# A change to a kernel

A Trainium2 kernel in raw Bass. Each change is traced through the code before it is run; then its result is given, and at the end why.

## The inputs

From the reference program:

~~~python
kernel_name = 'mk_vit_tower_d2_tok_img1024_r4_0c822b'
~~~

The reference program's inputs, by name, type and shape:

~~~text
x: float32 [32, 3, 96, 96]
L0_tok_W: float32 [768, 256]
L0_tok_b: float32 [256]
L0_tok_cls_token: float32 [1, 1, 256]
L0_tok_pos_embedding: float32 [1, 37, 256]
L0_tok_gamma: float32 [256]
L0_tok_beta: float32 [256]
L0_attn_time_maa_x: float32 [1, 1, 256]
L0_attn_time_maa_w: float32 [1, 1, 256]
L0_attn_time_maa_k: float32 [1, 1, 256]
L0_attn_time_maa_v: float32 [1, 1, 256]
L0_attn_time_maa_r: float32 [1, 1, 256]
L0_attn_time_maa_w1: float32 [256, 128]
L0_attn_time_maa_w2: float32 [4, 32, 256]
L0_attn_time_decay: float32 [1, 1, 256]
L0_attn_time_decay_w1: float32 [256, 64]
L0_attn_time_decay_w2: float32 [64, 256]
L0_attn_time_faaaa: float32 [16, 16]
L0_attn_W_r: float32 [256, 256]
L0_attn_W_k: float32 [256, 256]
L0_attn_W_v: float32 [256, 256]
L0_attn_W_o: float32 [256, 256]
L0_attn_ln_g: float32 [256]
L0_attn_ln_b: float32 [256]
L0_ffn_router_w: float32 [8, 256]
L0_ffn_w1: float32 [8, 1024, 256]
L0_ffn_w2: float32 [8, 256, 1024]
L0_ffn_expert_scale: float32 [8]
L1_attn_Wq: float32 [256, 512]
L1_attn_Wkv: float32 [256, 1024]
L1_attn_Wout: float32 [512, 256]
L1_attn_lambda_q1: float32 [32]
L1_attn_lambda_k1: float32 [32]
L1_attn_lambda_q2: float32 [32]
L1_attn_lambda_k2: float32 [32]
L1_attn_gamma: float32 [64]
L1_ffn_router_weight: float32 [32, 256]
L1_ffn_e_score_bias: float32 [32]
L1_ffn_gate_up_proj: float32 [32, 256, 256]
L1_ffn_down_proj: float32 [32, 256, 128]
L1_ffn_shared_gate_w: float32 [256, 256]
L1_ffn_shared_up_w: float32 [256, 256]
L1_ffn_shared_down_w: float32 [256, 256]
~~~

## The kernel

This version passes the check below. Parts that the changes do not touch are left out, as marked.

~~~python
import concourse.bass as bass
from concourse import mybir
from contextlib import ExitStack
F32 = mybir.dt.float32
F32R = mybir.dt.float32r
BF16 = mybir.dt.bfloat16
ALU = mybir.AluOpType
ACT = mybir.ActivationFunctionType
AX = mybir.AxisListType
P = 128
IMAGES, SEQ, C = 32, 37, 256
PATCHES = SEQ - 1
TOK = IMAGES * SEQ
KH = C // P
CH_IMAGES = 8
CH = CH_IMAGES * SEQ
CHUNKS = IMAGES // CH_IMAGES
STREAMS = CHUNKS
# ... lines 19 to 21 left out
LN_EPS = 1e-5
GT = 74
TILES = TOK // GT
# ... lines 25 to 31 stand in the diff
    ["tok_b", "cls", "tok_gamma", "tok_beta", "maa_x", "maa_w", "maa_k", "maa_v", "maa_r",
     "decay", "faaaa", "ln_g", "ln_b"])}
class Shared:
    pass
class Norm:
    def __init__(self, sem, name):
        self.mean_ready, self.centred, self.squared = sem(f"{name}_mean"), sem(f"{name}_centred"), sem(f"{name}_squared")
        self.var_ready, self.std_ready = sem(f"{name}_var"), sem(f"{name}_std")
        self.rstd_ready, self.normed = sem(f"{name}_rstd"), sem(f"{name}_normed")
# ... lines 41 to 44 left out
        self.top, self.take = sb("top", [GT, TILES, 8]), sb("take", [GT, TILES, 8])
# ... lines 46 to 48 left out
class Link:
    def __init__(self, eng, sem, it=0, per=0):
        self.eng, self.sem, self.base, self.n, self.per = eng, sem, it * per, 0, per
    def __call__(self, ins):
        self.n += 1
        ins.then_inc(self.sem, 1)
        self.eng.wait_ge(self.sem, self.base + self.n)
    def close(self):
        assert not self.per or self.n == self.per, (self.n, self.per)
def wait_alone(c, eng, sem, value):
    eng.wait_ge(sem, value)
    eng.sem_inc(c.passed, 1)
def over_halves(ap, k=KH):
    return ap.unsqueeze(1).to_broadcast([ap.shape[0], k, ap.shape[1]])
def norm_mean_pe(pe, c, nm, s, halves):
    for k in range(KH):
        last = pe.matmul(c.stat[s], c.mean_w[:, :], halves[k], start=(k == 0), stop=(k == KH - 1))
    last.then_inc(nm.mean_ready, 1)
def norm_var_pe(pe, c, nm, s, n):
    pe.wait_ge(nm.squared, n)
    for k in range(KH):
        last = pe.matmul(c.stat[s], c.mean_w[:, :], c.sq[s][:, k, :], start=(k == 0), stop=(k == KH - 1))
    last.then_inc(nm.var_ready, 1)
def norm_centre_dve(dve, c, nm, s, n, src):
    dve.wait_ge(nm.mean_ready, n)
    dve.tensor_tensor(c.xc[s][:, :, :], src, over_halves(c.stat[s]), ALU.subtract).then_inc(nm.centred, 1)
def norm_square_act(act, c, nm, s, n):
    act.wait_ge(nm.centred, n)
    act.activation(c.sq[s][:, :, :], c.xc[s][:, :, :], ACT.Square).then_inc(nm.squared, 1)
def norm_std_act(act, c, nm, s, n):
    act.wait_ge(nm.var_ready, n)
    act.activation(c.std[s][:, :], c.stat[s], ACT.Sqrt, bias=c.eps[:, :]).then_inc(nm.std_ready, 1)
def norm_scale_dve(dve, c, nm, s, n, out):
    dve.wait_ge(nm.std_ready, n)
    dve.reciprocal(c.rstd[s][:, :], c.std[s][:, :]).then_inc(nm.rstd_ready, 1)
    dve.wait_ge(nm.rstd_ready, n)
    dve.tensor_tensor(out, c.xc[s][:, :, :], over_halves(c.rstd[s][:, :]), ALU.mult).then_inc(nm.normed, 1)
def setup_stream_buffers(ctx, nc, c, tag):
    sb = lambda name, shape, dt=F32: ctx.enter_context(nc.sbuf_tensor(f"{tag}_{name}", shape, dt))
    c.xc = [sb(f"xc{s}", [P, KH, CH]) for s in range(STREAMS)]
    c.sq = [sb(f"sq{s}", [P, KH, CH]) for s in range(STREAMS)]
    c.std = [sb(f"std{s}", [P, CH]) for s in range(STREAMS)]
    c.rstd = [sb(f"rstd{s}", [P, CH]) for s in range(STREAMS)]
    c.ps = [ctx.enter_context(nc.psum_tensor(f"{tag}_ps{s}", [P, 2, 512], F32)) for s in range(STREAMS)]
    c.stat = [c.ps[s][:, 0, 0:CH] for s in range(STREAMS)]
def phase_tokens(nc, c):
    with ExitStack() as ctx:
        sb = lambda name, shape, dt=F32: ctx.enter_context(nc.sbuf_tensor(name, shape, dt))
        setup_stream_buffers(ctx, nc, c, "tk")
        S2 = range(STREAMS)
# ... lines 99 to 102 left out
        xn = [sb(f"xn{s}", [P, KH, CH]) for s in S2]
# ... lines 104 to 116 left out
        sem = c.sem
# ... lines 118 to 123 left out
        mix_ready, mix_applied, xf_ready, proj_ready, evacuated = (
            sem("mix_ready"), sem("mix_applied"), sem("xf_ready"), sem("proj_ready"), sem("evacuated"))
# ... lines 126 to 329 left out
def phase_scan(nc, c):
    SPAN = 2 * CH
    AHEAD = 3
    with ExitStack() as ctx:
        sb = lambda name, shape, dt=F32: ctx.enter_context(nc.sbuf_tensor(name, shape, dt))
        sem = c.sem
# ... lines 336 to 340 left out
        py = ctx.enter_context(nc.psum_tensor("py", [P, 2, 512], F32))
        v_out, kv_ready, scanned, rs_ready, summed, y_done = (
            sem("v_out"), sem("kv_ready"), sem("scanned"), sem("rs_ready"), sem("summed"), sem("y_done"))
# ... lines 344 to 346 left out
        with nc.Block() as block:
# ... lines 348 to 398 left out
            def _(pool):
                pool.dma_start(sel[:, :, :], c.dram["sel"]).then_inc(sel_ready, 16)
                pool.memset(rs[0][:, :], 0.0).then_inc(rs_ready, 1)
                pool.memset(rs[1][:, :], 0.0).then_inc(rs_ready, 1)
                pool.wait_ge(rs_ready, 2)
                with pool.Fori(0, HALVES) as i:
                    for j in range(HS):
                        pool.wait_ge(scanned, i * HS + j + 1)
                        wait_alone(c, pool, summed, i * HS + j + 1)
                        im = lambda t: t[:, :].rearrange("p (b t) -> p b t", t=SEQ)
                        rv = flat(c.r)[:, bass.ds(i * SPAN, SPAN)].rearrange("p (b t) -> p b t", t=SEQ)
                        pool.tensor_tensor(im(rs[j % 2])[:, :, 1:SEQ], im(state[j % 2])[:, :, 0:SEQ - 1], rv[:, :, 1:SEQ],
                                           ALU.mult).then_inc(rs_ready, 1)
def gate_weights_dve(dve, act_sems, c, r, experts, top, logits):
    exp_in, exp_out = act_sems
    E, T = experts, TILES
    link = Link(dve, r.step)
    two = top == 2
    ex = lambda ap: ap.unsqueeze(2).to_broadcast([GT, T, E])
# ... lines 418 to 430 left out
        last = dve.max(r.top[:, t, :], chosen_from[:, t, 0:E])
# ... lines 432 to 434 left out
        last = dve.match_replace(r.rest[:, t, 0:E + 8], r.take[:, t, :], chosen_from[:, t, 0:E + 8], PICKED)
# ... lines 436 to 455 left out
    dve.tensor_tensor(part(2), r.a[:, :, 0:E], part(1), ALU.subtract).then_inc(r.parts_ready, 1)
def phase_route(nc, c, tag, experts, top, rwkv_out):
    S2 = range(STREAMS)
    E = experts
    with ExitStack() as ctx:
        sb = lambda name, shape, dt=F32: ctx.enter_context(nc.sbuf_tensor(f"{tag}_{name}", shape, dt))
# ... lines 462 to 472 stand in the diff
        init = sem("init")
        router = c.router0 if top == 2 else c.router1
        exps = 2 if top == 2 else 1
        HT = TILES // 2
        turned_rows = [c.ps[1 + half][0:3 * EROWS, 1, :].bitcast(BF16)[:, 0:HT * GT] for half in range(2)]
        with nc.Block() as block:
            @block.sync
            def _(sp):
                sp.dma_start(ident[:, :], c.dram["ident"][0:GT, 0:GT]).then_inc(c.ident_loaded, 16)
            @block.tensor
            def _(pe):
                pe.wait_ge(c.ident_loaded, 16 * (1 if rwkv_out else 2))
                pe.wait_ge(c.late_loaded, c.late_count[tag] * 16)
                n = [s + 1 for s in S2]
                at = [slice(s * CH, (s + 1) * CH) for s in S2]
                if rwkv_out:
# ... lines 489 to 492 left out
                    for s in S2:
                        pe.wait_ge(y_affine, n[s])
                        for m in range(KH):
                            for k in range(KH):
# ... lines 497 to 505 stand in the diff
                for s in S2:
                    pe.wait_ge(nx.normed, n[s])
                    for t in range(CH // GT):
# ... lines 509 to 514 left out
                for t in range(TILES):
                    pe.transpose(turned_rows[t // HT][:, (t % HT) * GT:(t % HT + 1) * GT], r.parts[:, t, :], ident[:, :]) \
                        .then_inc(turned, 1)
            @block.vector
            def _(dve):
# ... lines 520 to 526 left out
                dve.wait_ge(c.late_loaded, c.late_count[tag] * 16)
                n = [s + 1 for s in S2]
                at = [slice(s * CH, (s + 1) * CH) for s in S2]
                if rwkv_out:
# ... lines 531 to 534 left out
                    for s in S2:
                        dve.wait_ge(ny.normed, n[s])
                        for k in range(KH):
# ... lines 538 to 550 stand in the diff
                dve.wait_ge(logits_ready, 1)
                gate_weights_dve(dve, (exp_in, exp_out), c, r, E, top,
                                 c.ps[0][0:GT, 1, 0:TILES * E].rearrange("p (t e) -> p t e", e=E))
# ... lines 554 to 559 stand in the diff
                    for s in S2:
                        norm_std_act(act, c, nm, s, n[s])
                for i in range(exps):
                    act.wait_ge(exp_in, i + 1)
                    act.activation(r.e[:, :, 0:E], r.a[:, :, 0:E], ACT.Exp).then_inc(exp_out, 1)
                for half in range(2):
                    act.wait_ge(turned, (half + 1) * HT)
                    act.activation(c.gates[:, half * HT * GT:(half + 1) * HT * GT], turned_rows[half], ACT.Copy).then_inc(rows_done, 1)
                act.wait_ge(rows_done, 2)
            @block.gpsimd
            def _(pool):
                n = [s + 1 for s in S2]
                at = [slice(s * CH, (s + 1) * CH) for s in S2]
                for s in S2:
                    pool.wait_ge(nx.normed, n[s])
                    pool.tensor_copy(c.hi[:, :, at[s]], xn[s][:, :, :]).then_inc(hi_done, 1)
                    pool.wait_ge(hi_done, n[s])
                    pool.tensor_tensor(c.lo[:, :, at[s]], xn[s][:, :, :],
                                       c.hi[:, :, at[s]].bitcast(F32), ALU.subtract).then_inc(lo_done, 1)
def phase_experts(nc, c, tag, units, gated, weights, after=None):
    UP, DOWN = 4, 2 if gated else 4
    WIDTH = KH * UP * P + DOWN * C
    EXP = 2 if gated else 1
    with ExitStack() as ctx:
        sb = lambda name, shape, dt=F32: ctx.enter_context(nc.sbuf_tensor(f"{tag}_{name}", shape, dt))
        sem = lambda name: c.sem(f"{tag}_{name}")
# ... lines 586 to 594 left out
        pu = [ctx.enter_context(nc.psum_tensor(f"{tag}_pu{j}", [P, 512], F32)) for j in range(UP)]
        pg = [ctx.enter_context(nc.psum_tensor(f"{tag}_pg{j}", [P, 512], F32)) for j in range(2)]
        pd = ctx.enter_context(nc.psum_tensor(f"{tag}_pd", [P, 2, 512], F32))
        loaded = [sem(f"w_loaded{b}") for b in range(2)]
# ... lines 599 to 614 left out
        with nc.Block() as block:
# ... lines 616 to 693 left out
            def _(act):
# ... lines 695 to 707 left out
            def _(dve):
# ... lines 709 to 715 left out
                def weigh(i, ch):
# ... lines 717 to 735 left out
                    dve.tensor_tensor(hlo[q][:, :, :], hid[q][:, :, :], hhi[q][:, :, :].bitcast(F32), ALU.subtract).then_inc(hid_split, 1)
                def add(i, ch):
                    dve.wait_ge(down_out, i * CHUNKS + ch + 1)
                    hv = c.h[:, :, ch * CH:(ch + 1) * CH]
                    dve.tensor_tensor(hv, pd[:, :, 0:CH], hv, ALU.add).then_inc(added, 1)
                weigh(0, 0)
                def body(i, b, pair, more):
                    for ch in range(CHUNKS):
                        if ch + 1 < CHUNKS:
                            weigh(i, ch + 1)
                        elif more:
# ... lines 747 to 990 stand in the diff
        def _(sp):
            for k in range(KH):
                sp.dma_start(c.dram["out"][k], c.h[:, k, :]).then_inc(c.stored, 16)
            sp.wait_ge(c.stored, 16 * KH)
def tower(nc, dram, stop="all"):
    with ExitStack() as ctx:
        sb = lambda name, shape, dt=F32: ctx.enter_context(nc.sbuf_tensor(name, shape, dt))
        c = Shared()
        c.dram = dram
        c.taken = []
        def sem(name):
            s = nc.alloc_semaphore(name)
            c.taken.append(s)
            return s
        c.sem = sem
# ... lines 1006 to 1013 left out
        c.router0, c.router1 = sb("router0", [P, KH, 8]), sb("router1", [P, KH, 32])
        c.escale, c.score_bias = sb("escale", [GT, 8]), sb("score_bias", [GT, 32])
# ... lines 1016 to 1022 stand in the diff
            build(nc, c, *args)
            nc.clear_and_free_semaphores(c.taken)
            nc.all_engine_barrier()
            c.taken = []
        with ExitStack() as rwkv:
            rb = lambda name, shape, dt=F32: rwkv.enter_context(nc.sbuf_tensor(name, shape, dt))
            c.r, c.k, c.w, c.y = (rb(name, [P, KH, TOK]) for name in ("r", "k", "w", "y"))
            c.red = rb("red", [P, HS, P])
            phase(phase_tokens)
# ... lines 1032 to 1043 stand in the diff
    import numpy as np
    import concourse.bacc as bacc
    from concourse.bass_utils import run_bass_kernel_spmd
# ... lines 1047 to 1049 left out
    def rows(w):
        return w.reshape(-1, P, w.shape[1]).transpose(1, 0, 2)
    put = {}
# ... lines 1053 to 1070 left out
    same = row[:, None, None] // HS == row[None, None, :] // HS
    j = np.arange(HS)[None, :, None]
    put["sel"] = (same & (row[:, None, None] % HS == j)).astype(f)
    put["red"] = (same & (row[None, None, :] % HS == j)).astype(f)
    put["router0"] = rows(a["L0_ffn_router_w"].T)
    put["router1"] = rows(a["L1_ffn_router_weight"].T)
# ... lines 1077 to 1083 stand in the diff
    w2 = a["L0_ffn_w2"].reshape(8, C, 2, 4, P).transpose(0, 2, 4, 3, 1)
    put["moe0"] = np.concatenate([w1.reshape(16, P, -1), w2.reshape(16, P, -1)], axis=2)
    shared = np.stack([a["L1_ffn_shared_gate_w"].reshape(2, P, C), a["L1_ffn_shared_up_w"].reshape(2, P, C)], axis=1)
# ... lines 1087 to 1097 left out
    dram = {name: nc.dram_tensor(f"in_{name}", v.shape, mybir.dt.from_np(v.dtype), kind="ExternalInput").ap()
            for name, v in ((n[3:], v) for n, v in arrays.items())}
    dram["out"] = nc.dram_tensor("out", (KH, P, TOK), F32, kind="ExternalOutput").ap()
# ... lines 1101 to 1103 left out
~~~

## The check

Each version is built for the chip and then run in the instruction-level simulator with its race detector on. The run must end, and the outputs must be finite and agree with the reference within bounds. A version can fail by a data race, a semaphore race, a deadlock, NaN or inf, wrong values, a read of memory that it has not written, or a refusal by the build. The simulator fills memory that was never written with NaN and refuses most reads of bytes that still belong to an earlier tile.

## Change 1, to the kernel above

~~~diff
--- before.py
+++ after.py
@@ -25,7 +25,8 @@
 EROWS = 34
 HEADS, HD = 8, 32
 LAMBDA_INIT = 0.8 - 0.6 * 2.718281828459045 ** -0.3
-PAIRS = CH_IMAGES // 2
+PAIRS = IMAGES // 2
+CHUNK_PAIRS = CH_IMAGES // 2
 QP = 64
 PAD_LOW, PICKED = -3.0e38, -3.2e38
 VEC = {name: i for i, name in enumerate(
@@ -462,11 +463,16 @@
         sem = lambda name: c.sem(f"{tag}_{name}")
         setup_stream_buffers(ctx, nc, c, tag)
         xn = [sb(f"xn{s}", [P, KH, CH]) for s in S2]
-        yn = [sb(f"yn{s}", [P, KH, CH]) for s in S2]
+        if rwkv_out:
+            yn = [sb(f"yn{s}", [P, KH, CH]) for s in S2]
+        else:
+            oT = [sb(f"oT{s}", [P, 4, CH]) for s in S2]
         ident = sb("ident", [GT, GT], BF16)
         r = Routing(sb, sem, E)
         ny, nx = c.norm(f"{tag}_ynorm"), c.norm(f"{tag}_xnorm")
         y_affine, wo_mm, h_added = sem("y_affine"), sem("wo_mm"), sem("h_added")
+        rms_done, rms_steps, o_normed, oT_out, oT_done = (
+            sem("rms_done"), sem("rms_steps"), sem("o_normed"), sem("oT_out"), sem("oT_done"))
         hi_done, lo_done = sem("hi_done"), sem("lo_done")
         logits_ready, exp_in, exp_out, turned, rows_done = (
             sem("logits_ready"), sem("exp_in"), sem("exp_out"), sem("turned"), sem("rows_done"))
@@ -497,9 +503,29 @@
                                 last = pe.matmul(c.ps[s][:, m, 0:CH], c.w_o[:, k, m * P:(m + 1) * P], yn[s][:, k, :],
                                                  start=(k == 0), stop=(k == KH - 1))
                         last.then_inc(wo_mm, 1)
-                for s in S2:
-                    if rwkv_out:
-                        pe.wait_ge(h_added, n[s])
+                else:
+                    for half in range(2):
+                        for s in S2:
+                            if half == 0:
+                                pe.wait_ge(o_normed, n[s])
+                            else:
+                                pe.wait_ge(oT_done, n[s])
+                            for m in range(2):
+                                block = 2 * half + m
+                                for p in range(CHUNK_PAIRS):
+                                    last = pe.matmul(c.ps[s][:, m, p * GT:(p + 1) * GT],
+                                                     c.o_tok[:, s * CHUNK_PAIRS + p, block * P:(block + 1) * P],
+                                                     c.ident_f[:, :], start=True, stop=True)
+                            last.then_inc(oT_out, 1)
+                    for s in S2:
+                        pe.wait_ge(oT_done, STREAMS + n[s])
+                        for m in range(KH):
+                            for k in range(4):
+                                last = pe.matmul(c.ps[s][:, m, 0:CH], c.w_out[:, k, m * P:(m + 1) * P], oT[s][:, k, :],
+                                                 start=(k == 0), stop=(k == 3))
+                        last.then_inc(wo_mm, 1)
+                for s in S2:
+                    pe.wait_ge(h_added, n[s])
                     norm_mean_pe(pe, c, nx, s, [c.h[:, k, at[s]] for k in range(KH)])
                 for s in S2:
                     norm_var_pe(pe, c, nx, s, n[s])
@@ -538,13 +564,24 @@
                             last = dve.tensor_scalar(yn[s][:, k, :], xn[s][:, k, :], c.vcol("ln_g", k), c.vcol("ln_b", k),
                                                      ALU.mult, ALU.add)
                         last.then_inc(y_affine, 1)
-                    for s in S2:
-                        dve.wait_ge(wo_mm, n[s])
-                        hv = c.h[:, :, at[s]]
-                        dve.tensor_tensor(hv, c.ps[s][:, :, 0:CH], hv, ALU.add).then_inc(h_added, 1)
-                for s in S2:
-                    if rwkv_out:
-                        dve.wait_ge(h_added, n[s])
+                else:
+                    dve.wait_ge(rms_done, 1)
+                    dve.tensor_scalar(c.o_ms[:, :, :], c.o_ms[:, :, :], 1e-8, None, ALU.add).then_inc(rms_steps, 1)
+                    dve.wait_ge(rms_steps, 1)
+                    dve.reciprocal(c.o_ms[:, :, :], c.o_ms[:, :, :]).then_inc(rms_steps, 1)
+                    dve.wait_ge(rms_steps, 2)
+                    for s in S2:
+                        pairs = slice(s * CHUNK_PAIRS, (s + 1) * CHUNK_PAIRS)
+                        by_head = c.o_tok[:, pairs, :].rearrange("p a (h d) -> p (a h) d", d=64)
+                        rec = c.o_ms[:, pairs, :].rearrange("p a h -> p (a h)")
+                        dve.tensor_tensor(by_head, by_head, rec.unsqueeze(2).to_broadcast([GT, CHUNK_PAIRS * HEADS, 64]),
+                                          ALU.mult).then_inc(o_normed, 1)
+                for s in S2:
+                    dve.wait_ge(wo_mm, n[s])
+                    hv = c.h[:, :, at[s]]
+                    dve.tensor_tensor(hv, c.ps[s][:, :, 0:CH], hv, ALU.add).then_inc(h_added, 1)
+                for s in S2:
+                    dve.wait_ge(h_added, n[s])
                     norm_centre_dve(dve, c, nx, s, n[s], c.h[:, :, at[s]])
                 for s in S2:
                     norm_scale_dve(dve, c, nx, s, n[s], xn[s][:, :, :])
@@ -554,6 +591,12 @@
             @block.scalar
             def _(act):
                 n = [s + 1 for s in S2]
+                if not rwkv_out:
+                    act.activation(c.o_ms[:, :, :], c.o_ms[:, :, :], ACT.Sqrt, scale=1.0 / 64).then_inc(rms_done, 1)
+                    for half in range(2):
+                        for s in S2:
+                            act.wait_ge(oT_out, half * STREAMS + n[s])
+                            act.activation(oT[s][:, 2 * half:2 * half + 2, :], c.ps[s][:, :, 0:CH], ACT.Copy).then_inc(oT_done, 1)
                 for nm in ((ny, nx) if rwkv_out else (nx,)):
                     for s in S2:
                         norm_square_act(act, c, nm, s, n[s])
@@ -747,244 +790,227 @@
                             weigh(i + 1, 0)
                         add(i, ch)
                 whole(dve, body)
-def phase_attention(nc, c):
-    G = 4
+def load_attention_sp(sp, c):
+    d = c.dram
+    for dst, src in ((c.wqkv[:, :, :, :], d["wqkv"]), (c.w_out[:, :, :], d["w_out"]),
+                     (c.pair_ident[:, :], d["pair_ident"]), (c.ident_f[:, :], d["ident_f"]),
+                     (c.lam4[:, :, :].rearrange("p a d -> p (a d)"), d["lambdas"].partition_broadcast(P)),
+                     (c.gam[0:64, :], d["gamma1"]), (c.gam[64:P, :], d["gamma1"])):
+        sp.dma_start(dst, src).then_inc(c.attn_loaded, 16)
+    sp.dma_start(c.router1[:, :, :], d["router1"]).then_inc(c.late_loaded, 16)
+    sp.dma_start(c.score_bias[:, :], d["score_bias"].partition_broadcast(GT)).then_inc(c.late_loaded, 16)
+ATTN_LOADS = 7
+def phase_qkv(nc, c):
+    S2 = range(STREAMS)
     with ExitStack() as ctx:
-        sb = lambda name, shape, dt=F32: ctx.enter_context(nc.sbuf_tensor(f"at_{name}", shape, dt))
-        pb = lambda name, shape: ctx.enter_context(nc.psum_tensor(f"at_{name}", shape, F32))
-        sem = lambda name: c.sem(f"at_{name}")
-        c.xc, c.sq = [sb("xc", [P, KH, CH])], [sb("sq", [P, KH, CH])]
-        c.std, c.rstd = [sb("std", [P, CH])], [sb("rstd", [P, CH])]
-        wqkv = sb("wqkv", [P, 3, KH, 512])
-        w_out = sb("w_out", [P, G, C])
-        x64 = sb("x64", [P, KH, CH_IMAGES, QP])
-        q64 = sb("q64", [P, G, CH_IMAGES, QP])
-        kT = sb("kT", [P, G, CH])
-        v2 = sb("v2", [P, PAIRS, 512])
-        dif = [sb(f"dif{b}", [P, G, G, SEQ]) for b in range(2)]
-        ex = [sb(f"ex{b}", [P, G, G, SEQ]) for b in range(2)]
-        top = sb("top", [P, G, G])
-        den = sb("den", [P, G, G])
-        wts = [sb(f"wts{b}", [P, HEADS, 2 * QP]) for b in range(2)]
-        wT = [sb(f"wT{b}", [P, HEADS, 2 * QP]) for b in range(2)]
-        o_sq = sb("o_sq", [P, 512])
-        o_ms = sb("o_ms", [P, PAIRS, HEADS])
-        o_tok = sb("o_tok", [P, PAIRS, 512])
-        o_n = sb("o_n", [P, PAIRS, 512])
-        oT = sb("oT", [P, G, CH])
-        gam = sb("gam", [P, 1])
-        lam4 = sb("lam4", [P, 4, HD])
-        lam_t = sb("lam_t", [P, 2, HD])
-        lam_s = sb("lam_s", [P, 2])
-        neg_lam = sb("neg_lam", [P, 1])
-        ident = sb("ident", [P, P])
-        score = pb("score", [P, G, 512])
-        pu = pb("pu", [P, 2, 512])
-        pw = pb("pw", [P, 2, 512])
-        c.stat = [pw[:, 0, 0:CH]]
-        banks = [pu[:, 0, :], pu[:, 1, :], pw[:, 0, :], pw[:, 1, :]]
+        sb = lambda name, shape, dt=F32: ctx.enter_context(nc.sbuf_tensor(f"qkv_{name}", shape, dt))
+        sem = lambda name: c.sem(f"qkv_{name}")
+        setup_stream_buffers(ctx, nc, c, "qkv")
+        xn = [sb(f"xn{s}", [P, KH, CH]) for s in S2]
+        lam_t, lam_s = sb("lam_t", [P, 2, HD]), sb("lam_s", [P, 2])
         nm = c.norm("attn_norm")
-        loaded, init, link_sem = sem("loaded"), sem("init"), sem("link")
-        x_ready, qk_out, q_done, k_done, v_out, v_done = (
-            sem("x_ready"), sem("qk_out"), sem("q_done"), sem("k_done"), sem("v_out"), sem("v_done"))
-        scores_out, tops_found, topped, exp_done, wts_done, turned, wT_done = (
-            sem("scores_out"), sem("tops_found"), sem("topped"), sem("exp_done"), sem("wts_done"), sem("turned"), sem("wT_done"))
-        o_out, squared, o_copied, ms_done, rms_done, o_normed, oT_out, oT_done, proj_out, chunk_done = (
-            sem("o_out"), sem("squared"), sem("o_copied"), sem("ms_done"), sem("rms_done"), sem("o_normed"),
-            sem("oT_out"), sem("oT_done"), sem("proj_out"), sem("chunk_done"))
-        consts_ready, steps, tail_steps = sem("consts_ready"), sem("steps"), sem("tail_steps")
-        lam_ready, lam_exp = sem("lam_ready"), sem("lam_exp")
-        d = c.dram
-        LOADS = 6
+        proj_out, evacuated, link_sem, lam_ready, lam_exp, zeroed = (
+            sem("proj_out"), sem("evacuated"), sem("link"), sem("lam_ready"), sem("lam_exp"), sem("zeroed"))
+        n = [s + 1 for s in S2]
+        at = [slice(s * CH, (s + 1) * CH) for s in S2]
+        GROUPS = 6
         with nc.Block() as block:
-            @block.sync
-            def _(sp):
-                sp.dma_start(wqkv[:, :, :, :], d["wqkv"]).then_inc(loaded, 16)
-                sp.dma_start(w_out[:, :, :], d["w_out"]).then_inc(loaded, 16)
-                sp.dma_start(ident[:, :], d["ident_f"]).then_inc(loaded, 16)
-                sp.dma_start(lam4[:, :, :].rearrange("p a d -> p (a d)"), d["lambdas"].partition_broadcast(P)).then_inc(loaded, 16)
-                for half in range(2):
-                    sp.dma_start(gam[64 * half:64 * half + 64, :], d["gamma1"]).then_inc(loaded, 16)
-                sp.dma_start(c.router1[:, :, :], d["router1"]).then_inc(c.late_loaded, 16)
-                sp.dma_start(c.score_bias[:, :], d["score_bias"].partition_broadcast(GT)).then_inc(c.late_loaded, 16)
             @block.tensor
             def _(pe):
-                pe.wait_ge(loaded, LOADS * 16)
-                pe.wait_ge(consts_ready, 1)
-                with pe.Fori(0, CHUNKS) as it:
-                    n = it + 1
-                    at = it * CH
-                    pe.wait_ge(chunk_done, n)
-                    norm_mean_pe(pe, c, nm, 0, [c.h[:, k, bass.ds(at, CH)] for k in range(KH)])
-                    norm_var_pe(pe, c, nm, 0, n)
-                    pe.wait_ge(nm.normed, n)
-                    for g in range(4):
-                        if g == 2:
-                            pe.wait_ge(q_done, it * 2 + 1)
-                        if g == 3:
-                            pe.wait_ge(q_done, it * 2 + 2)
-                        for mm in range(2):
-                            m = (g % 2) * 2 + mm
+                pe.wait_ge(c.attn_loaded, ATTN_LOADS * 16)
+                for s in S2:
+                    norm_mean_pe(pe, c, nm, s, [c.h[:, k, at[s]] for k in range(KH)])
+                for s in S2:
+                    norm_var_pe(pe, c, nm, s, n[s])
+                for g in range(GROUPS):
+                    for s in S2:
+                        if g == 0:
+                            pe.wait_ge(nm.normed, n[s])
+                        else:
+                            pe.wait_ge(evacuated, (g - 1) * STREAMS + s + 1)
+                        for half in range(2):
                             for k in range(KH):
-                                last = pe.matmul(banks[(g % 2) * 2 + mm][:, 0:CH], wqkv[:, g // 2, k, m * P:(m + 1) * P],
-                                                 x64[:, k, :, 0:SEQ], start=(k == 0), stop=(k == KH - 1))
-                        last.then_inc(qk_out, 1)
-                    for p in range(PAIRS):
-                        if p % 2 == 0:
-                            pe.wait_ge(k_done, it * 2 + p // 2 + 1)
-                        for k in range(KH):
-                            last = pe.matmul(banks[p], x64[:, k, 2 * p:2 * p + 2, :].rearrange("p b t -> p (b t)"),
-                                             wqkv[:, 2, k, :], start=(k == 0), stop=(k == KH - 1))
-                        last.then_inc(v_out, 1)
-                    def scores(p):
-                        pe.wait_ge(topped, it * PAIRS + p + 1)
-                        for b in range(2):
-                            img = 2 * p + b
-                            for m in range(G):
-                                for g in range(G):
-                                    last = pe.matmul(score[QP * b:QP * b + QP, g, m * SEQ:(m + 1) * SEQ],
-                                                     q64[HD * g:HD * g + HD, m, img, :],
-                                                     kT[HD * g:HD * g + HD, m, img * SEQ:(img + 1) * SEQ],
-                                                     start=True, stop=True, tile_position=(HD * g, QP * b))
-                        last.then_inc(scores_out, 1)
-                    scores(0)
-                    pe.wait_ge(v_done, it * PAIRS + PAIRS)
-                    for p in range(PAIRS):
-                        v = it * PAIRS + p
-                        if p + 1 < PAIRS:
-                            scores(p + 1)
-                        pe.wait_ge(wts_done, v + 1)
-                        if p:
-                            pe.wait_ge(wT_done, v)
-                        for h in range(HEADS):
-                            last = pe.transpose(pu[:, h // 4, (h % 4) * P:(h % 4 + 1) * P], wts[p % 2][:, h, :], ident[:, :])
-                        last.then_inc(turned, 1)
-                        pe.wait_ge(wT_done, v + 1)
-                        if p >= 2:
-                            pe.wait_ge(o_copied, v - 1)
-                        for h in range(HEADS):
-                            hd = 2 * (h % 4) + h // 4
-                            last = pe.matmul(pw[:, p % 2, hd * 64:(hd + 1) * 64], wT[p % 2][:, h, :],
-                                             v2[:, p, hd * 64:(hd + 1) * 64], start=True, stop=True)
-                        last.then_inc(o_out, 1)
-                    for p in range(PAIRS):
-                        pe.wait_ge(o_normed, it * PAIRS + p + 1)
-                        for m in range(G):
-                            last = pe.transpose(banks[p][:, m * P:(m + 1) * P], o_n[:, p, m * P:(m + 1) * P], ident[:, :])
-                        last.then_inc(oT_out, 1)
-                    pe.wait_ge(oT_done, it * PAIRS + PAIRS)
-                    for m in range(KH):
-                        for k in range(G):
-                            last = pe.matmul(score[:, m, 0:CH], w_out[:, k, m * P:(m + 1) * P], oT[:, k, :],
-                                             start=(k == 0), stop=(k == G - 1))
-                    last.then_inc(proj_out, 1)
+                                if g < 4:
+                                    m = (g % 2) * 2 + half
+                                    last = pe.matmul(c.ps[s][:, half, 0:CH], c.wqkv[:, g // 2, k, m * P:(m + 1) * P],
+                                                     xn[s][:, k, :], start=(k == 0), stop=(k == KH - 1))
+                                else:
+                                    p = (g - 4) * 2 + half
+                                    last = pe.matmul(c.ps[s][0:GT, half, :], xn[s][:, k, p * GT:(p + 1) * GT],
+                                                     c.wqkv[:, 2, k, :], start=(k == 0), stop=(k == KH - 1))
+                        last.then_inc(proj_out, 1)
             @block.scalar
             def _(act):
+                for s in S2:
+                    norm_square_act(act, c, nm, s, n[s])
+                for s in S2:
+                    norm_std_act(act, c, nm, s, n[s])
+                for g in range(GROUPS):
+                    for s in S2:
+                        act.wait_ge(proj_out, g * STREAMS + s + 1)
+                        if g < 4:
+                            dst, src = (c.q, c.k)[g // 2][:, (g % 2) * 2:(g % 2) * 2 + 2, at[s]], c.ps[s][:, :, 0:CH]
+                        else:
+                            first = s * CHUNK_PAIRS + (g - 4) * 2
+                            dst, src = c.v[:, first:first + 2, :], c.ps[s][0:GT, :, :]
+                        act.activation(dst, src, ACT.Copy).then_inc(evacuated, 1)
                 act.wait_ge(lam_ready, 1)
                 act.activation(lam_s[:, :], lam_s[:, :], ACT.Exp).then_inc(lam_exp, 1)
-                with act.Fori(0, CHUNKS) as it:
-                    n = it + 1
-                    norm_square_act(act, c, nm, 0, n)
-                    norm_std_act(act, c, nm, 0, n)
-                    for g in range(2):
-                        act.wait_ge(qk_out, it * 4 + g + 1)
-                        for mm in range(2):
-                            last = act.activation(q64[:, 2 * g + mm, :, 0:SEQ],
-                                                  banks[2 * g + mm][:, 0:CH].rearrange("p (b t) -> p b t", t=SEQ), ACT.Copy)
-                        last.then_inc(q_done, 1)
-                    for p in range(PAIRS):
-                        act.wait_ge(v_out, it * PAIRS + p + 1)
-                        act.activation(v2[:, p, :], banks[p], ACT.Copy).then_inc(v_done, 1)
-                    for p in range(PAIRS):
-                        v = it * PAIRS + p
-                        act.wait_ge(topped, v + 2)
-                        act.activation(ex[p % 2][:, :, :, :], dif[p % 2][:, :, :, :], ACT.Exp, scale=HD ** -0.5).then_inc(exp_done, 1)
-                        act.wait_ge(turned, v + 1)
-                        act.activation(wT[p % 2][:, :, :].rearrange("p (a h) q -> p a (h q)", a=2), pu[:, :, :], ACT.Copy).then_inc(wT_done, 1)
-                        act.wait_ge(o_out, v + 1)
-                        act.activation(o_tok[:, p, :], pw[:, p % 2, :], ACT.Copy).then_inc(o_copied, 1)
-                        act.wait_ge(o_copied, v + 1)
-                        if p:
-                            act.wait_ge(ms_done, v)
-                        act.activation(o_sq[:, :], o_tok[:, p, :], ACT.Square).then_inc(squared, 1)
-                    act.wait_ge(ms_done, it * PAIRS + PAIRS)
-                    act.activation(o_ms[:, :, :], o_ms[:, :, :], ACT.Sqrt, scale=1.0 / 64).then_inc(rms_done, 1)
-                    for p in range(PAIRS):
-                        act.wait_ge(oT_out, it * PAIRS + p + 1)
-                        act.activation(oT[:, :, p * 2 * SEQ:(p + 1) * 2 * SEQ].rearrange("p m (b t) -> p m b t", t=SEQ),
-                                       banks[p].rearrange("p (m b t) -> p m b t", m=G, b=2)[:, :, :, 0:SEQ],
-                                       ACT.Copy).then_inc(oT_done, 1)
             @block.vector
             def _(dve):
+                for s in S2:
+                    norm_centre_dve(dve, c, nm, s, n[s], c.h[:, :, at[s]])
+                for s in S2:
+                    norm_scale_dve(dve, c, nm, s, n[s], xn[s][:, :, :])
+                dve.wait_ge(c.attn_loaded, ATTN_LOADS * 16)
                 link = Link(dve, link_sem)
-                for t in (x64, q64, wts[0], wts[1]):
-                    dve.memset(t[:], 0.0).then_inc(init, 1)
-                dve.sem_inc(chunk_done, 1)
-                dve.sem_inc(topped, 1)
-                dve.wait_ge(init, 4)
-                dve.wait_ge(loaded, LOADS * 16)
-                link(dve.tensor_tensor(lam_t[:, :, :], lam4[:, 0::2, :], lam4[:, 1::2, :], ALU.mult))
+                link(dve.tensor_tensor(lam_t[:, :, :], c.lam4[:, 0::2, :], c.lam4[:, 1::2, :], ALU.mult))
                 dve.tensor_reduce(lam_s[:, :], lam_t[:, :, :], AX.X, ALU.add).then_inc(lam_ready, 1)
+                link(dve.tensor_scalar(c.gam[:, :], c.gam[:, :], 1.0 - LAMBDA_INIT, None, ALU.mult))
+                link(dve.tensor_scalar(c.w_out[:, :, :], c.w_out[:, :, :], c.gam[:, 0:1], None, ALU.mult))
                 dve.wait_ge(lam_exp, 1)
-                link(dve.tensor_tensor(neg_lam[:, :], lam_s[:, 1:2], lam_s[:, 0:1], ALU.subtract))
-                link(dve.tensor_scalar(neg_lam[:, :], neg_lam[:, :], -LAMBDA_INIT, None, ALU.add))
-                link(dve.tensor_scalar(gam[:, :], gam[:, :], 1.0 - LAMBDA_INIT, None, ALU.mult))
-                dve.tensor_scalar(w_out[:, :, :], w_out[:, :, :], gam[:, 0:1], None, ALU.mult).then_inc(consts_ready, 1)
-                with dve.Fori(0, CHUNKS) as it:
-                    n = it + 1
-                    at = it * CH
-                    norm_centre_dve(dve, c, nm, 0, n, c.h[:, :, bass.ds(at, CH)])
-                    dve.wait_ge(nm.std_ready, n)
-                    dve.reciprocal(c.rstd[0][:, :], c.std[0][:, :]).then_inc(nm.rstd_ready, 1)
-                    dve.wait_ge(nm.rstd_ready, n)
-                    im = lambda t: t.rearrange("p (b t) -> p b t", t=SEQ)
-                    for k in range(KH):
-                        last = dve.tensor_tensor(x64[:, k, :, 0:SEQ], im(c.xc[0][:, k, :]), im(c.rstd[0][:, :]), ALU.mult)
-                    last.then_inc(nm.normed, 1)
-                    for g in range(2):
-                        dve.wait_ge(qk_out, it * 4 + 2 + g + 1)
-                        dve.tensor_copy(kT[:, 2 * g:2 * g + 2, :], (pu if g == 0 else pw)[:, :, 0:CH]).then_inc(k_done, 1)
-                    def less_top(p):
-                        v = it * PAIRS + p
-                        dve.wait_ge(scores_out, v + 1)
-                        sc = score[:, :, 0:G * SEQ].rearrange("p g (m t) -> p g m t", t=SEQ)
-                        dve.tensor_reduce(top[:, :, :], sc, AX.X, ALU.max).then_inc(tops_found, 1)
-                        dve.wait_ge(tops_found, v + 1)
-                        dve.tensor_tensor(dif[p % 2][:, :, :, :], sc, top[:, :, :].unsqueeze(3).to_broadcast([P, G, G, SEQ]),
-                                          ALU.subtract).then_inc(topped, 1)
-                    less_top(0)
-                    for p in range(PAIRS):
-                        v = it * PAIRS + p
-                        if p + 1 < PAIRS:
-                            less_top(p + 1)
-                        e = ex[p % 2]
-                        link = Link(dve, steps, v, 4)
-                        dve.wait_ge(exp_done, v + 1)
-                        link(dve.tensor_reduce(den[:, :, :], e[:, :, :, :], AX.X, ALU.add))
-                        link(dve.reciprocal(den[:, :, :], den[:, :, :]))
-                        link(dve.tensor_scalar(den[:, 1::2, :], den[:, 1::2, :], neg_lam[:, 0:1], None, ALU.mult))
-                        link(dve.tensor_tensor(e[:, :, :, :], e[:, :, :, :], den[:, :, :].unsqueeze(3).to_broadcast([P, G, G, SEQ]), ALU.mult))
-                        link.close()
-                        for b in range(2):
-                            rows = slice(QP * b, QP * b + QP)
-                            last = dve.tensor_tensor(
-                                wts[p % 2][rows, :, QP * b:QP * b + SEQ].rearrange("p (u m) t -> p u m t", u=2),
-                                e[rows, 0::2, :, :], e[rows, 1::2, :, :], ALU.add)
-                        last.then_inc(wts_done, 1)
-                        dve.wait_ge(squared, v + 1)
-                        dve.tensor_reduce(o_ms[:, p, :], o_sq[:, :].rearrange("p (h d) -> p h d", d=64), AX.X, ALU.add).then_inc(ms_done, 1)
-                    dve.wait_ge(rms_done, n)
-                    link = Link(dve, tail_steps, it, 2)
-                    link(dve.tensor_scalar(o_ms[:, :, :], o_ms[:, :, :], 1e-8, None, ALU.add))
-                    link(dve.reciprocal(o_ms[:, :, :], o_ms[:, :, :]))
-                    link.close()
-                    for p in range(PAIRS):
-                        hd = lambda t: t[:, p, :].rearrange("p (h d) -> p h d", d=64)
-                        dve.tensor_tensor(hd(o_n), hd(o_tok), o_ms[:, p, :].unsqueeze(2).to_broadcast([P, HEADS, 64]),
-                                          ALU.mult).then_inc(o_normed, 1)
-                    dve.wait_ge(proj_out, n)
-                    hv = c.h[:, :, bass.ds(at, CH)]
-                    dve.tensor_tensor(hv, score[:, 0:KH, 0:CH], hv, ALU.add).then_inc(chunk_done, 1)
+                link(dve.tensor_tensor(c.neg_lam[:, :], lam_s[:, 1:2], lam_s[:, 0:1], ALU.subtract))
+                link(dve.tensor_scalar(c.neg_lam[:, :], c.neg_lam[:, :], -LAMBDA_INIT, None, ALU.add))
+            @block.gpsimd
+            def _(pool):
+                for t in c.k_diag + c.q_pad + c.wts:
+                    pool.memset(t[:], 0.0).then_inc(zeroed, 1)
+                pool.wait_ge(zeroed, 6)
+def sweep(eng, stages):
+    lags = [lag for lag, stage in stages]
+    first = max(lags) + max(lags) % 2
+    loops = (PAIRS - first) // 2
+    def peeled(steps):
+        for t in steps:
+            for lag, stage in stages:
+                if 0 <= t - lag < PAIRS:
+                    stage(t - lag, (t - lag) % 2)
+    peeled(range(first))
+    with eng.Fori(0, loops) as it:
+        for u in range(2):
+            for lag, stage in stages:
+                stage(it * 2 + (first + u - lag), (u - lag) % 2)
+    peeled(range(first + 2 * loops, PAIRS + max(lags)))
+def phase_pairs(nc, c):
+    COMPS, G = 2 * HEADS, 4
+    with ExitStack() as ctx:
+        sb = lambda name, shape, dt=F32: ctx.enter_context(nc.sbuf_tensor(f"pr_{name}", shape, dt))
+        pb = lambda name, shape: ctx.enter_context(nc.psum_tensor(f"pr_{name}", shape, F32))
+        sem = lambda name: c.sem(f"pr_{name}")
+        dif, ex = [sb(f"dif{b}", [P, COMPS, SEQ]) for b in range(2)], [sb(f"ex{b}", [P, COMPS, SEQ]) for b in range(2)]
+        top, den = [sb(f"top{b}", [P, COMPS]) for b in range(2)], [sb(f"den{b}", [P, COMPS]) for b in range(2)]
+        wT = [sb(f"wT{b}", [GT, HEADS, GT]) for b in range(2)]
+        o_sq = [sb(f"o_sq{b}", [GT, 512]) for b in range(2)]
+        score = [pb(f"score{b}", [P, 2, 512]) for b in range(2)]
+        turned_w = pb("turned_w", [GT, 2, 512])
+        o_ps = [pb(f"o{b}", [GT, 512]) for b in range(2)]
+        prepped, scored, maxed, topped, exp_done = sem("prepped"), sem("scored"), sem("maxed"), sem("topped"), sem("exp_done")
+        den_steps, den_done, scaled, combined = sem("den_steps"), sem("den_done"), sem("scaled"), sem("combined")
+        turned, wT_done, o_out, squared, ms_done = sem("turned"), sem("wT_done"), sem("o_out"), sem("squared"), sem("ms_done")
+        by_bank = lambda ap: ap.rearrange("p (a c) t -> p a c t", a=2)
+        by_image = lambda ap: ap.rearrange("p m (b t) -> p m b t", b=2)
+        with nc.Block() as block:
+            @block.tensor
+            def _(pe):
+                def scores(t, b):
+                    pe.wait_ge(prepped, t + 1)
+                    pe.wait_ge(topped, t + 1)
+                    for img in range(2):
+                        for m in range(G):
+                            last = pe.matmul(score[b][QP * img:QP * img + QP, m // 2, (m % 2) * G * SEQ:(m % 2 + 1) * G * SEQ],
+                                             c.q_pad[b][:, m, img, :],
+                                             c.k_diag[b][:, m, img, :, :].rearrange("p g t -> p (g t)"),
+                                             start=True, stop=True, tile_position=(0, QP * img))
+                    last.then_inc(scored, 1)
+                def turn(t, b):
+                    pe.wait_ge(combined, t + 3)
+                    pe.wait_ge(wT_done, t + 1)
+                    for h in range(HEADS):
+                        last = pe.matmul(turned_w[:, h // 4, (h % 4) * GT:(h % 4 + 1) * GT], c.wts[b][:, h, :],
+                                         c.pair_ident[:, :], start=True, stop=True)
+                    last.then_inc(turned, 1)
+                def weigh_v(t, b):
+                    pe.wait_ge(wT_done, t + 2)
+                    pe.wait_ge(squared, t + 1)
+                    for h in range(HEADS):
+                        last = pe.matmul(o_ps[b][:, h * 64:(h + 1) * 64], wT[b][:, h, :],
+                                         c.v[:, t, h * 64:(h + 1) * 64] if isinstance(t, int) else
+                                         c.v[:, bass.ds(t, 1), h * 64:(h + 1) * 64].rearrange("p o d -> p (o d)"),
+                                         start=True, stop=True)
+                    last.then_inc(o_out, 1)
+                sweep(pe, [(0, scores), (3, turn), (4, weigh_v)])
+            @block.scalar
+            def _(act):
+                act.sem_inc(exp_done, 2)
+                act.sem_inc(wT_done, 1)
+                act.sem_inc(squared, 2)
+                def exponentials(t, b):
+                    act.wait_ge(topped, t + 3)
+                    act.wait_ge(combined, t + 1)
+                    act.activation(ex[b][:, :, :], dif[b][:, :, :], ACT.Exp, scale=HD ** -0.5).then_inc(exp_done, 1)
+                def copy_turned(t, b):
+                    act.wait_ge(turned, t + 3)
+                    act.wait_ge(o_out, t + 1)
+                    act.activation(wT[b][:, :, :].rearrange("p (a h) t -> p a (h t)", a=2),
+                                   turned_w[:, :, 0:4 * GT], ACT.Copy).then_inc(wT_done, 1)
+                def copy_o(t, b):
+                    act.wait_ge(o_out, t + 3)
+                    act.activation(c.o_tok[:, t, :] if isinstance(t, int) else
+                                   c.o_tok[:, bass.ds(t, 1), :].rearrange("p o d -> p (o d)"), o_ps[b][:, :], ACT.Copy)
+                    act.wait_ge(ms_done, t + 1)
+                    act.activation(o_sq[b][:, :], o_ps[b][:, :], ACT.Square).then_inc(squared, 1)
+                sweep(act, [(1, exponentials), (3, copy_turned), (4, copy_o)])
+            @block.vector
+            def _(dve):
+                dve.sem_inc(topped, 2)
+                dve.sem_inc(ms_done, 2)
+                def prepare(t, b):
+                    wait_alone(c, dve, scored, t + 1)
+                    of_pair = lambda x, rows: by_image(x[rows, :, bass.ds(t * 2 * SEQ, 2 * SEQ)])
+                    for g in range(G):
+                        rows = slice(HD * g, HD * g + HD)
+                        dve.tensor_copy(c.k_diag[b][rows, :, :, g, :], of_pair(c.k, rows))
+                    dve.tensor_copy(c.q_pad[b][:, :, :, 0:SEQ], of_pair(c.q, slice(0, P))).then_inc(prepped, 1)
+                def less_top(t, b):
+                    dve.wait_ge(scored, t + 3)
+                    sc = score[b][:, :, 0:2 * G * SEQ].rearrange("p a (c t) -> p a c t", t=SEQ)
+                    dve.tensor_reduce(top[b][:, :].rearrange("p (a c) -> p a c", a=2), sc, AX.X, ALU.max).then_inc(maxed, 1)
+                    dve.wait_ge(maxed, t + 1)
+                    dve.wait_ge(exp_done, t + 1)
+                    dve.tensor_tensor(by_bank(dif[b][:, :, :]), sc,
+                                      by_bank(top[b][:, :].unsqueeze(2).to_broadcast([P, COMPS, SEQ])), ALU.subtract).then_inc(topped, 1)
+                def denominators(t, b):
+                    dve.wait_ge(exp_done, t + 3)
+                    dve.tensor_reduce(den[b][:, :], ex[b][:, :, :], AX.X, ALU.add).then_inc(den_steps, 1)
+                    dve.wait_ge(den_steps, t * 2 + 1)
+                    dve.reciprocal(den[b][:, :], den[b][:, :]).then_inc(den_steps, 1)
+                    dve.wait_ge(den_steps, t * 2 + 2)
+                    dve.tensor_scalar(den[b][:, 1::2], den[b][:, 1::2], c.neg_lam[:, 0:1], None, ALU.mult).then_inc(den_done, 1)
+                def mean_squares(t, b):
+                    dve.wait_ge(squared, t + 3)
+                    dve.tensor_reduce(c.o_ms[:, t, :] if isinstance(t, int) else
+                                      c.o_ms[:, bass.ds(t, 1), :].rearrange("p o h -> p (o h)"),
+                                      o_sq[b][:, :].rearrange("p (h d) -> p h d", d=64), AX.X, ALU.add).then_inc(ms_done, 1)
+                sweep(dve, [(0, prepare), (1, less_top), (2, denominators), (5, mean_squares)])
+            @block.gpsimd
+            def _(pool):
+                pool.sem_inc(scored, 2)
+                pool.sem_inc(combined, 2)
+                pool.sem_inc(turned, 2)
+                pool.sem_inc(o_out, 2)
+                def combine(t, b):
+                    pool.wait_ge(den_done, t + 1)
+                    e = ex[b]
+                    pool.tensor_tensor(e[:, :, :], e[:, :, :], den[b][:, :].unsqueeze(2).to_broadcast([P, COMPS, SEQ]),
+                                       ALU.mult).then_inc(scaled, 1)
+                    pool.wait_ge(scaled, t + 1)
+                    pool.wait_ge(turned, t + 1)
+                    for img in range(2):
+                        rows = slice(QP * img, QP * img + QP)
+                        last = pool.tensor_tensor(c.wts[b][rows, :, SEQ * img:SEQ * img + SEQ],
+                                                  e[rows, 0::2, :], e[rows, 1::2, :], ALU.add)
+                    last.then_inc(combined, 1)
+                sweep(pool, [(2, combine)])
 def phase_store(nc, c):
     with nc.Block() as block:
         @block.sync
@@ -1016,7 +1042,7 @@
         c.gates = sb("gates", [3 * EROWS, TOK], BF16)
         c.late_loaded, c.scan_tables_loaded = c.sem("late_loaded"), c.sem("scan_tables_loaded")
         c.passed = c.sem("passed")
-        c.ident_loaded, c.stored = c.sem("ident_loaded"), c.sem("stored")
+        c.ident_loaded, c.stored, c.attn_loaded = c.sem("ident_loaded"), c.sem("stored"), c.sem("attn_loaded")
         c.late_count = {"route0": 3, "route1": 5}
         c.taken = []
         def phase(build, *args):
@@ -1032,12 +1058,23 @@
             phase(phase_scan)
             phase(phase_route, "route0", 8, 2, True)
         if stop != "rwkv":
-            phase(phase_experts, "moe0", 16, False, dram["moe0"])
-            if stop != "moe0":
-                phase(phase_attention)
-                if stop != "attn":
-                    phase(phase_route, "route1", 32, 6, False)
-                    phase(phase_experts, "moe1", 17, True, dram["moe1"])
+            with ExitStack() as attention:
+                ab = lambda name, shape, dt=F32: attention.enter_context(nc.sbuf_tensor(name, shape, dt))
+                c.w_out, c.pair_ident, c.ident_f = ab("w_out", [P, 4, C]), ab("pair_ident", [P, GT]), ab("ident_f", [GT, GT])
+                c.lam4, c.gam, c.neg_lam = ab("lam4", [P, 4, HD]), ab("gam", [P, 1]), ab("neg_lam", [P, 1])
+                c.wqkv = ab("wqkv", [P, 3, KH, 512])
+                phase(phase_experts, "moe0", 16, False, dram["moe0"], lambda sp: load_attention_sp(sp, c))
+                c.o_tok, c.o_ms = ab("o_tok", [GT, PAIRS, 512]), ab("o_ms", [GT, PAIRS, HEADS])
+                with ExitStack() as heads:
+                    hb = lambda name, shape: heads.enter_context(nc.sbuf_tensor(f"at_{name}", shape, F32))
+                    c.q, c.k, c.v = hb("q", [P, 4, TOK]), hb("k", [P, 4, TOK]), hb("v", [GT, PAIRS, 512])
+                    c.k_diag = [hb(f"k_diag{b}", [P, 4, 2, 4, SEQ]) for b in range(2)]
+                    c.q_pad = [hb(f"q_pad{b}", [P, 4, 2, QP]) for b in range(2)]
+                    c.wts = [hb(f"wts{b}", [P, HEADS, GT]) for b in range(2)]
+                    phase(phase_qkv)
+                    phase(phase_pairs)
+                phase(phase_route, "route1", 32, 6, False)
+            phase(phase_experts, "moe1", 17, True, dram["moe1"])
         phase_store(nc, c)
 STOP = "all"
 def kernel(**inputs):
@@ -1077,7 +1114,9 @@
     put["escale"] = a["L0_ffn_expert_scale"].reshape(1, 8)
     put["score_bias"] = a["L1_ffn_e_score_bias"].reshape(1, 32)
     put["ident"] = np.eye(P, dtype=mybir.dt.np(BF16))
-    put["ident_f"] = np.eye(P, dtype=f)
+    put["ident_f"] = np.eye(GT, dtype=f)
+    put["pair_ident"] = np.concatenate([np.eye(QP, SEQ, dtype=f), np.zeros((QP, SEQ), f), np.zeros((QP, SEQ), f),
+                                        np.eye(QP, SEQ, dtype=f)]).reshape(2, 2, QP, SEQ).transpose(0, 2, 1, 3).reshape(P, GT)
     part_row = np.arange(3 * EROWS)[:, None] % EROWS
     put["pick_id"] = (part_row == np.arange(EROWS)[None, :]).astype(mybir.dt.np(BF16))
     w1 = a["L0_ffn_w1"].reshape(8, 2, 512, KH, P).transpose(0, 1, 4, 3, 2)
~~~

### Trace

1. Hunks in order.
- Constants: `PAIRS` = 16, `CHUNK_PAIRS` = 4.
- `phase_route` buffers: `oT` [128,4,296] per stream for route1; semaphores `rms_done`, `rms_steps`, `o_normed`, `oT_out`, `oT_done`.
- Route PE: identity matmuls of `c.o_tok` into `c.ps[s]`, then the `w_out` projection; `h_added` is now waited on in both routes.
- Route DVE and ACT: Sqrt and reciprocal of `c.o_ms`, `c.o_tok` scaled in place, copies to `oT`.
- `phase_attention` replaced by `load_attention_sp`, `phase_qkv`, `sweep`, `phase_pairs`.
- `tower`: `attn_loaded` persists; new SBUF tensors span phases.
- Host: `ident_f` 74x74, `pair_ident` [128,74].

2. `sweep` counts. DVE lags 0,1,2,5: first = 6, loops = 5, loop steps 6 to 15, tail 16 to 20. PE and ACT: first = 4, loops = 6, tail 16 to 19. Pool: first = 2, loops = 7, tail 16 and 17. Inside the loop the buffer is `(u - lag) % 2`; first is even, so this is the parity of t. Each stage runs for t = 0 to 15 once.

3. Meaning of the semaphores in `phase_pairs`. With two initial increments, pair t done gives value t+3 on `scored`, `topped`, `exp_done`, `combined`, `turned`, `o_out`, `squared`, `ms_done`; a wait for t+1 means pair t-2 is done. `wT_done` starts at 1, so t+1 means pair t-1 and t+2 means pair t. Do the initial increments make a wait ambiguous? `scored`: Pool adds 2; `scores(0)` needs `prepped` 1, which needs `scored >= 1`. That wait is met by the single `sem_inc(scored, 2)` only, so PE's increments come later. `turn(0)` waits `combined >= 3`, after Pool's initial increments. The other initial increments lie on the same engine as the later ones, ahead of them.

4. Deadlock? PE step t runs scores(t), turn(t-3), weigh_v(t-4). turn(t-3) needs combine(t-3) (Pool step t-1) and copy_turned(t-4) (ACT step t-1). weigh_v(t-4) needs copy_turned(t-4) and copy_o(t-6). ACT step t needs less_top(t-1) (DVE step t), turn(t-3) and weigh_v(t-4) (PE step t). DVE step t: prepare(t) needs scores(t-2), less_top(t-1) needs scores(t-1), denominators(t-2) needs exp(t-2) (ACT step t-1), mean_squares(t-5) needs copy_o(t-5) (ACT step t-1). Same-step edges run DVE to PE, DVE to ACT, PE to ACT, DVE to Pool, with no cycle.

5. Buffer reuse, front half. `k_diag[b]`, `q_pad[b]`: prepare(t) follows `wait_alone(c, dve, scored, t + 1)`, scores(t-2) complete; the Trainium skill, "TensorE: Matmul & The Clock Gate", states that matmuls end in program order, so the last increment covers all. `score[b]`: `pe.wait_ge(topped, t + 1)`. `dif[b]`: `dve.wait_ge(exp_done, t + 1)`. `ex[b]`: `act.wait_ge(combined, t + 1)`. `top[b]` write at t: `scored >= t+3` implies scores(t), which waited for less_top(t-2). `den[b]` write: `exp_done >= t+3` implies exp(t), which waited for combine(t-2). `wts[b]`: `pool.wait_ge(turned, t + 1)`. Each of these has a wait chain behind it.

6. Back half. `turned_w` is single: turn(t) waits copy_turned(t-1). `wT[b]`: `act.wait_ge(o_out, t + 1)`. `o_sq[b]`: `act.wait_ge(ms_done, t + 1)`. `o_ps[b]` is read twice in `copy_o`: the Copy into `c.o_tok` carries no increment, the Square behind it carries `then_inc(squared, 1)`. Can weigh_v(t+2) overwrite `o_ps[b]` while the Copy of t still reads? It waits `squared >= t+3`, the completion of the Square of t. The Trainium skill, "PSUM — Partial Sum Buffer", calls ScalarE's queue strict FIFO, and the passing kernel's `last.then_inc(q_done, 1)` over two activations leaned on the same order; the Copy is ahead of the Square in that FIFO, and both only read `o_ps`. This closes on queue order rather than on a wait of its own, so it stays the weakest point. The same holds for the four `k_diag` copies ahead of `then_inc(prepped, 1)` and Pool's `last.then_inc(combined, 1)`.

7. Phase ends. In `phase_pairs` the last `ms_done` increments are not waited on by DVE, and in `phase_qkv` ACT's last `evacuated` (value 24) has no waiter, before `nc.clear_and_free_semaphores(c.taken)`. Is the clear ordered with them? The removed code also ended with an unwaited `then_inc(chunk_done, 1)`, and `lo_done` ends so; what the block exit drains is not printed, so no finding is drawn.

8. PSUM. `phase_pairs`: 2x2 + 2 + 2 = 8 banks, exactly full. Score outputs are 148 columns at 0 and 148, in column tiles 0 and 64 with K = 128, one row tile; all matmuls are start and stop, so cleared bits lose no data. `turned_w` holds 4x74 = 296 columns per bank. In `phase_qkv`, group 0 writes bank 0 of `c.ps[s]` after `nm.normed`, so after the last read of `c.stat`; group g waits `evacuated` (g-1)*4+s+1, the copy of the same stream. Last wait: g = 5, s = 3 gives 20.

9. Values. `k_diag` is zero off its blocks (six memsets, `zeroed` 6), so component c = 4m+g = 2h+u; `den[:, 1::2]` takes `neg_lam`, and head h = 2m + g//2. The old code had weight slot 4u'+m mapped to `hd = 2 * (h % 4) + h // 4` = 2m+u', the same head, so natural order of `c.v` agrees. `pair_ident` reshapes to [img, half, 64, 37], transposes to [img, 64, half, 37]: image 0 rows map to columns 0 to 36, image 1 rows to 37 to 73, pad rows to zero. `wT[k, q] = wts[q, k]`, block diagonal. Pad query rows score 0, weights are finite, so zero times them gives no NaN. Route1: `oT_done` s+1 and 4+s+1 match the copies; blocks 2*half+m fill `oT` in order. `gam` halves and `w_out` scaling are chained by `link`; `lam_s` by `lam_ready` and `lam_exp`.

10. Loads. Seven DMAs, waited at 112, the full count. The call of `after` in the experts' SP code is left out; the parameter exists in the passing version. `late_loaded` still reaches 5x16.

11. SBUF per partition. Attention scope: 4096+296+296+512+8+12288 = 17496 B; `o_tok` 32768, `o_ms` 512; `q`, `k` 37888, `v` 32768, `k_diag` 9472, `q_pad` 4096, `wts` 4736, sum 88960. `phase_qkv` adds `xc` 9472, `sq` 9472, `std` and `rstd` 9472, `xn` 9472, about 38150 with `lam`. That is 177900 B. Persistent tensors: `h` 9472, `hi` and `lo` up to 18944, `gates` 2368, routers 320, a total near 209000 B plus `w_o`, `mean_w` and vectors, whose lines are left out. The Trainium skill, "SBUF — State Buffer", gives about 208 KiB (212992 B) usable when the scratch is reserved. The margin is about 4000 B against unseen tensors: `mean_w` 512 B and `w_o` 2048 B if persistent would leave about 1400 B. The total cannot be closed.

12. Weighing. No certain fault is shown by the printed lines. The possible ones, by order met: SBUF space in `phase_qkv`, tight but not shown over; then the Copy out of `o_ps[b]` without an increment, the riskiest new access, closed by `pe.wait_ge(squared, t + 1)` on the Square behind it. The forecast is a pass, with a space refusal next and a race after it.

Verdict before the run: it passes the check (chance of passing: 60 in 100).

### Result

The version failed with a data race.

~~~text
RaceCondition: Serialization hazard (Pool instruction with Q7 core 0 reading SBUF partitions 64-79 then Pool instruction with Q7 core 4 reading SBUF partitions 64-79): the earlier instruction is Pool instruction #145 and engine Pool is only synchronized with Pool instructions through #143 when the current instruction issues; two Q7 cores both reading, or both writing, the same 16 SBUF partitions at the same time can corrupt data and hang the Pool engine (seen on trn2 hardware). Make the Pool engine wait for the earlier instruction's completion before it issues the current one.
Earlier instruction:
I-4198 :  PL TensorTensor out=[dt.float32@at_wts0_set+37925:[[592, 64], [74, 8], [1, 37]]] in=[dt.float32@pr_ex0_set+37888:[[592, 64], [74, 8], [1, 37]], dt.float32@pr_ex0_set+37925:[[592, 64], [74, 8], [1, 37]]] op=AluOpType.add  update:S[pr_combined]++1
Current instruction:
I-4202 :  PL TensorTensor wait:S[pr_den_done]>=R[Pool_tmp_4199] out=[dt.float32@pr_ex1_set:[[592, 128], [1, 592]]] in=[dt.float32@pr_ex1_set:[[592, 128], [1, 592]], dt.float32@pr_den1_set:[[16, 128], [1, 16], [0, 37]]] op=AluOpType.mult  update:S[pr_scaled]++1
~~~

## Trying a fix

The message names two Pool instructions of adjacent pairs in `combine`. The earlier, #145 (I-4198), is the add for `img` = 1: its inputs in `pr_ex0` start at partition 64, and since Q7 cores are counted from an operand's start partition, core 0 reads partitions 64-79. The current one, I-4202, is the next pair's multiply over all 128 partitions of `pr_ex1`, where core 4 reads partitions 64-79. Pool is synchronized only through #143, the multiply that `pool.wait_ge(scaled, t + 1)` covers. The next `combine` waits just `den_done`, which DVE raises without looking at the previous add. The change set this off with its half-height operands. The repair tried here makes Pool wait for the second add itself, as the message asks. Its `combined` increment gives value t + 3, so a wait for t + 3 after it serves every pair and the phase end. The two adds need none between them: both put 64 partitions on cores 0-3, on disjoint ranges. The other printed Pool compute instructions start at partition 0.

~~~diff
--- before.py
+++ after.py
@@ -1011,4 +1011,5 @@
                                                   e[rows, 0::2, :], e[rows, 1::2, :], ALU.add)
                     last.then_inc(combined, 1)
+                    pool.wait_ge(combined, t + 3)
                 sweep(pool, [(2, combine)])
 def phase_store(nc, c):
~~~

Starting from 2, pair t brings `combined` to exactly t + 3, and only Pool increments it, so the wait ends without help from another engine and adds no cycle. The next multiply then issues after the `img` = 1 add is complete. No buffer or space total changes. The remaining risk is a second fault in the later back half or in route1, which the stopped run may not have reached, such as the unmarked Copy in `copy_o`. A pass is likely. Chance of passing: 80 in 100.

The patched version passed the check.

The pass confirms that the reported hazard is gone and that no second fault stopped the check; the patched version was not run on a chip. The wait cures the fault. It gives up the overlap between one pair's last add and the next pair's multiply. Placed at the end of `combine`, it also covers the last pair before the phase ends. The pass does not prove the other hunks one by one.

## Why change 1 failed

The deciding rule comes from the message: two Q7 cores must not read the same 16 partitions at once, even in different tensors. Consecutive Pool instructions are no barrier between the cores.

Before the change these adds ran on DVE (`last = dve.tensor_tensor(`), and the removed phase had no Pool block. The message reports corruption and hangs on trn2; a chip was not run.

The trace in hindsight. No step compared the last Pool instruction of `combine(t-1)` with the first of `combine(t)`. Step 5 went buffer by buffer and ended "Each of these has a wait chain behind it"; `ex0` and `ex1` are different buffers, so the pair never came up.

Step 6 touched the line but asked only what its increment covers: "The same holds for ... Pool's `last.then_inc(combined, 1)`". Queue order serves the two adds, whose work lies on the same cores, but it does not hold one core back for another. The increment is not the fault: the patched version keeps it and waits on it.

The lines at fault are new with the change and printed in full, so step 12's "No certain fault is shown by the printed lines" missed a fault that stands in them.

The counts of steps 2, 3 and 11 recount correctly. The two risks of step 12 did not decide the case: the build fitted, and the Copy out of `o_ps[b]` without an increment stands unchanged in the patched version, which settles nothing for the chip.

To carry over. When two Pool compute instructions have operands with different start partitions, including across loop trips, count the cores from each start. The two adds of one pair start at different partitions but share none, so they need no such wait. Make this check even when the two only read and touch different tensors in the same partitions.
